# A change to a kernel

A Trainium2 kernel in raw Bass. Each change is traced through the code before it is run; then its result is given, and at the end why.

## The inputs

From the reference program:

~~~python
kernel_name = 'mk_gnn_preln_d2_gnn_r32_6b7f76'
~~~

The reference program's inputs, by name, type and shape:

~~~text
x: float32 [50000, 128]
src: int32 [50000]
dst: int32 [50000]
edge_weight: float32 [50000]
L0_gnn_W_lin: float32 [128, 128]
L0_gnn_Wf1: float32 [50, 128]
L0_gnn_bf1: float32 [128]
L0_gnn_Wf2: float32 [128, 128]
L0_gnn_bf2: float32 [128]
L0_gnn_Wm1: float32 [128, 128]
L0_gnn_bm1: float32 [128]
L0_gnn_Wm2: float32 [128, 128]
L0_gnn_bm2: float32 [128]
L1_gnn_W_self: float32 [128, 128]
L1_gnn_b_self: float32 [128]
L1_gnn_W_neigh: float32 [128, 128]
L1_gnn_b_neigh: float32 [128]
~~~

## The kernel

This version passes the check below. Parts that the changes do not touch are left out, as marked.

~~~python
from contextlib import ExitStack
import numpy as np
import concourse.bass as bass
from concourse import mybir
N_ROWS = 50000
C = 128
P = 128
QT = 4
QROWS = QT * P
QUADS = -(-N_ROWS // QROWS)
ROWS = QUADS * QROWS
TABLE_ROWS = ROWS + P
# ... lines 13 to 15 left out
BASIS_AT = (0, 64)
TILES = QUADS * QT
# ... lines 18 to 21 left out
UT = 2 * QT
UNITS = ROWS // (UT * P)
AHEAD = 2
LAG = 18
BIN = 2 * P
BINS = ROWS // BIN
BTILES = 3
BCAP = BTILES * P
RW = C + 2
# ... lines 31 to 36 stand in the diff
KEPT_FROM = KEEP_AT - 11
KEPT = QUADS - KEPT_FROM
HI, LO = -(-ROWS // 4096), 32
ZEROS = 2 * CHAINS * UT * W2
TOP = 40.0
LOG2 = 0.6931471805599453
# ... lines 43 to 68 left out
def there(q):
    return not isinstance(q, int) or 0 <= q < QUADS
# ... lines 71 to 89 left out
def over_slots(eng, step):
# ... lines 91 to 96 left out
    at = KEPT_FROM // 4
# ... lines 98 to 107 left out
def gnn_kernel(nc, ins, out_dram):
# ... lines 109 to 112 left out
    with ExitStack() as ctx:
# ... lines 114 to 130 left out
        cols = sb("cols", [P, 16])
# ... lines 132 to 139 left out
        bf2 = sb("bf2", [P, C])
        bm2 = sb("bm2", [P, C])
        bself = sb("bself", [P, C])
        bneigh = sb("bneigh", [P, C])
        weights = [(ident, "ident"), (lower, "lower"), (cols, "cols"), (wlin, "wlin"), (wf1, "wf1"), (wf2, "wf2"),
                   (wm1, "wm1"), (wm2, "wm2"), (wself, "wself"), (wneigh, "wneigh")]
        rows = [(bf2, "bf2"), (bm2, "bm2"), (bself, "bself"), (bneigh, "bneigh")]
        weights_loaded = sem("weights_loaded")
# ... lines 148 to 150 left out
        psum = ctx.enter_context(nc.psum_tensor("psum", [P, 8, 512], f32))
        bank = [psum[:, k, :] for k in range(8)]
# ... lines 153 to 159 left out
        third, quarter = consts[:, 3 * P:3 * P + 3], consts[:, 3 * P + 3:3 * P + 7]
# ... lines 161 to 163 left out
        firsts = sb("firsts", [P, TILES])
        first_row = sb("first_row", [1, TILES], i32)
        start_row = sb("start_row", [1, HI * LO], i32)
        flag = sb("flag", [1, 1], i32)
        bin_row = sb("bin_row", [1, BINS], i32)
        pos = sb("pos", [P, TILES], i32)
        reach = sb("reach", [P, TILES // 2, WT])
        bias3 = sb("bias3", [P, 4, QROWS], bf16)
        ones3 = sb("ones3", [P, P], bf16)
# ... lines 173 to 179 stand in the diff
        weights += [(src_cols, "src_cols")]
        def row_values(row, at, n, high):
            return nc.values_load_multi_w_load_instructions(
                row[0:1, bass.ds(at, n)], engines=[mybir.EngineType.SP], min_val=0, max_val=high,
                skip_runtime_bounds_check_because="sums of counts and sorted indices, each at most the number of rows")[1]
# ... lines 185 to 202 left out
        with ExitStack() as sems:
            def s0(name):
                return ctx.enter_context(nc.semaphore("s0_" + name))
# ... lines 206 to 216 left out
            cur = sems.enter_context(nc.sbuf_tensor("cur", [P, TILES], i32))
            nxt = sems.enter_context(nc.sbuf_tensor("nxt", [P, TILES], i32))
            ends = sems.enter_context(nc.sbuf_tensor("ends", [P, 2, TILES], i32))
            curf = sems.enter_context(nc.sbuf_tensor("curf", [P, TILES], f32))
            nxtf = sems.enter_context(nc.sbuf_tensor("nxtf", [P, TILES], f32))
            lastf = sems.enter_context(nc.sbuf_tensor("lastf", [P, TILES], f32))
            bad = sems.enter_context(nc.sbuf_tensor("bad", [P, TILES], f32))
            hi_lo = sems.enter_context(nc.sbuf_tensor("hi_lo", [P, 2, TILES], i32))
            hi_lof = sems.enter_context(nc.sbuf_tensor("hi_lof", [P, 2, TILES], f32))
            hot_hi = sems.enter_context(nc.sbuf_tensor("hot_hi", [P, TILES, HI], mybir.dt.float8e4))
            hot_lo = sems.enter_context(nc.sbuf_tensor("hot_lo", [P, TILES, LO], mybir.dt.float8e4))
# ... lines 228 to 235 left out
            part = sems.enter_context(nc.sbuf_tensor("part", [P, 12, C], f32))
            partb = sems.enter_context(nc.sbuf_tensor("partb", [P, 12, C], bf16))
            bins = sems.enter_context(nc.sbuf_tensor("bins", [P, TILES], i32))
            binf = sems.enter_context(nc.sbuf_tensor("binf", [P, TILES], f32))
            onehot = sems.enter_context(nc.sbuf_tensor("onehot", [P, PAIRS, 2 * BINS], mybir.dt.float8e4))
            tri_b = sems.enter_context(nc.sbuf_tensor("tri_b", [P, P], bf16))
            ends2_b = sems.enter_context(nc.sbuf_tensor("ends2_b", [P, 2 * P], bf16))
            prefix_b = sems.enter_context(nc.sbuf_tensor("prefix_b", [P, P], bf16))
            select = sems.enter_context(nc.sbuf_tensor("select", [P, GROUP, P], bf16))
            pair_counts = sems.enter_context(nc.sbuf_tensor("pair_counts", [P, GROUPS, 2, BINS], f32))
            pair_sums = sems.enter_context(nc.sbuf_tensor("pair_sums", [P, GROUPS, BINS], bf16))
            total = sems.enter_context(nc.sbuf_tensor("total", [P, BINS], f32))
            running = sems.enter_context(nc.sbuf_tensor("running", [P, BINS], f32))
            bin_start = sems.enter_context(nc.sbuf_tensor("bin_start", [P, BINS], f32))
            over = sems.enter_context(nc.sbuf_tensor("over", [P, BINS], f32))
            base = sems.enter_context(nc.sbuf_tensor("base", [P, GROUPS, 2, BINS], i32))
            base_parts = sems.enter_context(nc.sbuf_tensor("base_parts", [P, GROUPS, 2, BINS], i32))
            base_b = sems.enter_context(nc.sbuf_tensor("base_b", [P, GROUPS, 2, BINS], bf16))
            posf = sems.enter_context(nc.sbuf_tensor("posf", [P, TILES], f32))
            onehots, select_ready, pairs_counted = s0("onehots"), s0("select_ready"), s0("pairs_counted")
            counts_taken, totals_ready, prefix_ready = s0("counts_taken"), s0("totals_ready"), s0("prefix_ready")
            base_ready, ranked, rank_taken, tri_ready = s0("base_ready"), s0("ranked"), s0("rank_taken"), s0("tri_ready")
            dst_loaded, hots_ready, counted4, by4_ready = s0("dst_loaded"), s0("hots_ready"), s0("counted4"), s0("by4_ready")
# ... lines 259 to 264 stand in the diff
            def _(sp):
                for t, a in ((cur[:], ins["dst_flat"][0:ROWS].rearrange("(p t) -> p t", p=P)),
                             (nxt[:], ins["dst_flat"][1:ROWS + 1].rearrange("(p t) -> p t", p=P)),
                             (ends[:, 0, :], ins["tile_first"].partition_broadcast(P)),
                             (ends[:, 1, :], ins["tile_last"].partition_broadcast(P)),
                             (first_row[0:1, :], ins["tile_first"].unsqueeze(0))):
                    sp.dma_start(t, a).then_inc(dst_loaded, 16)
                sp.dma_start(consts[:], ins["consts"]).then_inc(consts_loaded, 16)
                for t, name in weights:
                    sp.dma_start(t[:], ins[name]).then_inc(weights_loaded, 16)
                for t, name in rows:
                    sp.dma_start(t[:], ins[name].partition_broadcast(P)).then_inc(weights_loaded, 16)
# ... lines 277 to 283 left out
                sp.dma_start(start_row[0:1, :], off_dram.unsqueeze(0)).then_inc(starts_in, 16)
                sp.wait_ge(starts_in, 16)
                sp.wait_ge(pads_set, 16 * 3)
                sp.wait_ge(weights_loaded, 16 * (len(weights) + len(rows)))
            @block.vector
            def _(dve):
                done = [0]
                def link(ins_):
                    done[0] += 1
                    ins_.then_inc(chain, 1)
                    dve.wait_ge(chain, done[0])
# ... lines 295 to 309 left out
                nc.vector.tensor_tensor(hot_lo[:], iota[:, 0:LO].unsqueeze(1).broadcast_to([P, TILES, LO]),
                                        hi_lof[:, 1, :].unsqueeze(2).broadcast_to([P, TILES, LO]), ALU.is_equal, saturate=False).then_inc(hots_ready, 1)
                dve.wait_ge(weights_loaded, 16 * (len(weights) + len(rows)))
                nc.vector.tensor_copy(ends2_b[:], ends2[:])
                nc.vector.tensor_copy(prefix_b[:], prefix[:])
                nc.vector.tensor_copy(tri_b[:], tri[:]).then_inc(tri_ready, 1)
# ... lines 316 to 318 left out
                for k in range(CHUNKS):
                    nc.vector.tensor_tensor(onehot[:].rearrange("p r (h b) -> p (r h) b", h=2)[:, k * per:(k + 1) * per, :],
                                            iota4[:, 0:BINS].unsqueeze(1).broadcast_to([P, per, BINS]),
                                            binf[:, k * per:(k + 1) * per].unsqueeze(2).broadcast_to([P, per, BINS]), ALU.is_equal, saturate=False).then_inc(onehots, 1)
# ... lines 323 to 327 left out
                        nc.vector.tensor_scalar(reach[half, :, w], firsts[half, :].rearrange("p (g h) -> p h g", h=2)[:, h, :],
                                                iota3[half, w:w + 1], None, ALU.add)
                link(nc.vector.tensor_tensor(bad[:], curf[:], nxtf[:], ALU.is_gt))
                link(nc.vector.tensor_reduce(out=violations[:, 0:1], in_=bad[:], axis=AX.X, op=ALU.add))
                link(nc.vector.tensor_tensor(bad[:], lastf[:], firsts[:], ALU.subtract))
                link(nc.vector.tensor_scalar(curf[:], bad[:], float(SPAN - 1), None, ALU.is_gt))
# ... lines 334 to 353 stand in the diff
                dve.wait_ge(counted4, 1)
                link(nc.vector.tensor_copy(by4[:], bank[0][:, 0:4 * HI]))
                link(nc.vector.tensor_scalar(count_cols[:, 0, :], by4[:, 0:HI], quarter[:, 0:1], None, ALU.mult))
                for a in range(1, 4):
                    last = nc.vector.scalar_tensor_tensor(out=count_cols[:, a, :], in0=by4[:, a * HI:(a + 1) * HI], scalar=quarter[:, a:a + 1],
                                                          in1=count_cols[:, a - 1, :], op0=ALU.mult, op1=ALU.add)
# ... lines 360 to 363 left out
                nc.vector.tensor_copy(per_hi[0:HI, :], bank[1][0:HI, 0:LO]).then_inc(per_hi_ready, 1)
                link(nc.vector.tensor_scalar(too_many[:, 0, :], bank[2][0:HI, 0:LO], float(SPAN), None, ALU.is_gt))
# ... lines 366 to 370 left out
                link(nc.vector.tensor_copy(pair_counts[:].rearrange("p g h b -> p g (h b)"), psum[:, 4:8, 0:2 * BINS]))
                nc.vector.tensor_tensor(pair_sums[:], pair_counts[:, :, 0, :], pair_counts[:, :, 1, :], ALU.add).then_inc(counts_taken, 1)
                dve.wait_ge(totals_ready, 1)
                link(nc.vector.tensor_copy(total[:], bank[1][:, 0:BINS]))
                link(nc.vector.tensor_tensor_scan(running[:], ones[:, 0:1].broadcast_to([P, BINS]), total[:], 0.0, ALU.mult, ALU.add))
                link(nc.vector.tensor_tensor(bin_start[:], running[:], total[:], ALU.subtract))
                nc.vector.tensor_copy(bin_row[0:1, :], bin_start[0:1, :])
                link(nc.vector.tensor_scalar(over[:], total[:], float(BCAP), None, ALU.is_gt))
                link(nc.vector.tensor_reduce(out=violations[:, 5:6], in_=over[:], axis=AX.X, op=ALU.add))
                dve.wait_ge(prefix_ready, 1)
                link(nc.vector.tensor_tensor(base[:, :, 0, :], psum[:, 4:8, 0:BINS], bin_start[:].unsqueeze(1).broadcast_to([P, GROUPS, BINS]), ALU.add))
                link(nc.vector.tensor_tensor(base[:, :, 1, :], base[:, :, 0, :], pair_counts[:, :, 0, :], ALU.add))
# ... lines 383 to 400 stand in the diff
                for q in range(QUADS):
                    last = nc.tensor.matmul(bank[0][:, 0:4 * HI], hot_lo[:, QT * q:QT * q + QT, :].rearrange("p t l -> p (t l)"),
                                            hot_hi[:, QT * q:QT * q + QT, :].rearrange("p t h -> p (t h)"), start=(q == 0), stop=(q == QUADS - 1))
                last.then_inc(counted4, 1)
                pe.wait_ge(tri_ready, 1)
                per = PAIRS // CHUNKS
                for r in range(PAIRS):
# ... lines 408 to 410 left out
                    last = nc.tensor.matmul(bank[4 + g][:, 0:2 * BINS], ends2_b[:, GROUP - 1 - j:GROUP - 1 - j + P], onehot[:, r, :],
                                            start=(j == 0), stop=(j == GROUP - 1 or r == PAIRS - 1))
# ... lines 413 to 416 left out
                nc.tensor.matmul(bank[2][0:HI, 0:LO], counts_by_block, eye32, start=True, stop=True).then_inc(sums_ready, 1)
                nc.tensor.matmul(bank[3][0:HI, 0:LO], counts_by_block, upper32, start=True, stop=False)
                pe.wait_ge(per_hi_ready, 1)
                nc.tensor.matmul(bank[3][0:HI, 0:LO], upper_hi[:, 0:HI], per_hi[:], start=False, stop=True).then_inc(starts_summed, 1)
                pe.wait_ge(counts_taken, 1)
                pe.wait_ge(per_hi_ready, 1)
                for g in range(GROUPS):
                    last = nc.tensor.matmul(bank[1][:, 0:BINS], ones3[0:GROUP, :], pair_sums[0:GROUP, g, :], start=(g == 0), stop=(g == GROUPS - 1))
                last.then_inc(totals_ready, 1)
                for g in range(GROUPS):
                    last = nc.tensor.matmul(bank[4 + g][:, 0:BINS], prefix_b[0:GROUP, :], pair_sums[0:GROUP, g, :], start=True, stop=(g == 0))
                    for earlier in range(g):
                        last = nc.tensor.matmul(bank[4 + g][:, 0:BINS], ones3[0:GROUP, :], pair_sums[0:GROUP, earlier, :], start=False, stop=(earlier == g - 1))
# ... lines 430 to 448 stand in the diff
        xg = sb("xg", [P, 2, QT, C])
        stats = sb("stats", [P, QT, 6])
        mv = sb("mv", [P, QT, 2])
        ve = sb("ve", [P, QT])
        lnv = sb("lnv", [P, QT])
# ... lines 454 to 486 left out
        with nc.If(unfit == 0), ExitStack() as fast:
# ... lines 488 to 490 left out
            with ExitStack() as sems:
# ... lines 492 to 517 left out
                n_rel, n_hot, n_agg, n_aggT = sa("n_rel"), sa("n_hot"), sa("n_agg"), sa("n_aggT")
# ... lines 519 to 525 left out
                x_hot, x_sum, x_src, x_pos, x_rows = sa("x_hot"), sa("x_sum"), sa("x_src"), sa("x_pos"), sa("x_rows")
                x_ones = sa("x_ones")
                u_ps, turn_ps, proj_ps, filt_ps, _, _, nu_ps, node_ps = bank
# ... lines 529 to 541 left out
                def _(sp):
# ... lines 543 to 621 left out
                def _(pool):
# ... lines 623 to 630 left out
                    def scatter(q, par):
                        pool.wait_ge(x_rows, q + 1)
# ... lines 633 to 649 left out
                def _(dve):
                    def take_src(q, par):
                        nc.vector.tensor_copy(srcs[:, par, :], src_cols[:, bass.ds(QT * q, QT)]).then_inc(src_ready, 1)
                    def row_stats(source, stats_, done):
                        for t in range(QT):
                            last = nc.vector.bn_stats(out=stats_[:, t, :], in_=source[:, t, :])
                        last.then_inc(done, 1)
                    def row_aggr(q, stats_, mv_, has_stats, done):
# ... lines 658 to 661 left out
                        last.then_inc(done, 1)
                    def square_root(q, root, out, has_root, done):
                        dve.wait_ge(has_root, q + 1)
                        nc.vector.tensor_tensor(out, root, root, ALU.mult).then_inc(done, 1)
                    def times_var(q, mv_, squared_root, out, has_square, done):
                        dve.wait_ge(has_square, q + 1)
                        nc.vector.scalar_tensor_tensor(out=out, in0=mv_[:, :, 1], scalar=eps, in1=squared_root,
                                                       op0=ALU.add, op1=ALU.mult).then_inc(done, 1)
                    def correction(q, ratio, out, has_ratio, done):
                        dve.wait_ge(has_ratio, q + 1)
                        nc.vector.tensor_scalar(out, ratio, -0.5, 1.5, ALU.mult, ALU.add).then_inc(done, 1)
                    def inverse_root(q, factor, root, out, has_factor, used, done):
# ... lines 674 to 676 left out
                        nc.vector.tensor_tensor(out, factor, root, ALU.mult).then_inc(done, 1)
                    def mean_shift(q, mv_, rstd_, out, has_rstd, done):
                        dve.wait_ge(has_rstd, q + 1)
                        nc.vector.scalar_tensor_tensor(out=out, in0=mv_[:, :, 0], scalar=minus_one, in1=rstd_,
                                                       op0=ALU.mult, op1=ALU.mult).then_inc(done, 1)
                    def soften(q, ups, low, l, out, has_l, used, done):
                        dve.wait_ge(has_l, q + 1)
                        wait_used(dve, used, q, 1)
                        nc.vector.scalar_tensor_tensor(out=out, in0=ups, scalar=low, in1=l, op0=ALU.add, op1=ALU.max).then_inc(done, 1)
# ... lines 686 to 689 left out
                    def message(q, par):
                        dve.wait_ge(e_proj, q + 1)
                        dve.wait_ge(e_filter_sb, q + 1)
                        nc.vector.tensor_tensor(msgw[:, par, :, 0:C], proj_ps[:].rearrange("p (t c) -> p t c", t=QT),
                                                efs[:].rearrange("p (t c) -> p t c", t=QT), ALU.mult).then_inc(e_msg, 1)
                    def window_dst(j, par):
                        dve.wait_ge(win_loaded[par], half_count(j, par, 64))
                        nc.vector.tensor_scalar(rel[:], win[:, par, :, :, C], qhalf[:, bass.ds(j, 1)], None, ALU.subtract).then_inc(n_rel, 1)
                    def one_hots(j, par):
                        dve.wait_ge(n_rel, j + 1)
                        wait_used(dve, n_agg, j, 2)
                        nc.vector.tensor_tensor(hot[:, par, :, :, :], by_half(iota4[:])[:, 0, :, :].unsqueeze(2).broadcast_to([P, 2, WT, P]),
                                                rel[:].unsqueeze(3).broadcast_to([P, 2, WT, P]), ALU.is_equal).then_inc(n_hot, 1)
# ... lines 703 to 719 left out
                    def edge_hots(q, par):
                        dve.wait_ge(x_keys[par], half_count(q, par, 32))
                        wait_used(dve, x_sum, q, 2)
                        nc.vector.tensor_tensor(hotT[:, par, :, :, :], dst_keys[:, par, :].rearrange("p (g e) -> p g e", g=2).unsqueeze(2).broadcast_to([P, 2, WT, P]),
                                                reach[:, bass.ds(2 * q, 2), :].unsqueeze(3).broadcast_to([P, 2, WT, P]), ALU.is_equal).then_inc(x_hot, 1)
                    def row_keys(q, par):
# ... lines 726 to 728 left out
                        nc.vector.tensor_copy(posq[:, par, :], pos[:, bass.ds(QT * q, QT)]).then_inc(x_pos, 1)
                    def step(s, even, odd, pair, slot, late):
# ... lines 731 to 769 left out
                        if there(s):
                            dve.wait_ge(gathered[even], half_count(s, even, 64))
# ... lines 772 to 789 left out
                def _(act):
                    coef = 1.0 / (2.0 * float(CENTERS[1] - CENTERS[0]) ** 2)
                    half = cols[:, 4:5]
                    def make_basis(j, slot):
                        act.wait_ge(ew_loaded, 32 * j + 32)
                        nc.scalar.activation(distance, ew[:, 0, :], ACT.Square, bias=negc).then_inc(squared, 1)
# ... lines 796 to 799 left out
                    def clamp(q, ups, high, c, has_u, done):
                        act.wait_ge(has_u, q + 1)
                        nc.scalar.activation(c, ups, ACT.Relu, bias=high, scale=-1.0).then_inc(done, 1)
                    def exponential(q, c, e, has_c, done):
                        act.wait_ge(has_c, q + 1)
                        nc.scalar.activation(e, c, ACT.Exp, bias=top, scale=-1.0).then_inc(done, 1)
                    def logarithm(q, e, l, has_e, soft, done):
                        act.wait_ge(has_e, q + 1)
                        wait_used(act, soft, q, 1)
                        nc.scalar.activation(l, e, ACT.Ln, bias=half, scale=0.5).then_inc(done, 1)
                    def log_var(q, mv_, l, has_var, done):
                        act.wait_ge(has_var, q + 1)
                        nc.scalar.activation(l, mv_[:, :, 1], ACT.Ln, bias=eps).then_inc(done, 1)
                    def first_root(q, l, out, has_ln, used, done):
                        act.wait_ge(has_ln, q + 1)
                        wait_used(act, used, q, 1)
                        nc.scalar.activation(out, l, ACT.Exp, scale=-0.5).then_inc(done, 1)
                    def norm_relu(source, rstd_, shift_, out, done):
                        for t in range(QT):
                            last = nc.scalar.activation(out[:, t, :], source[:, t, :], ACT.Relu, bias=shift_[:, t:t + 1], scale=rstd_[:, t:t + 1])
                        last.then_inc(done, 1)
                    def evacuate(q, out, ps, ready, used, done, func=ACT.Copy):
                        act.wait_ge(ready, q + 1)
                        wait_used(act, used, q, 1)
                        nc.scalar.activation(out, ps, func).then_inc(done, 1)
# ... lines 825 to 829 left out
                    def rows_out(q, par):
# ... lines 831 to 834 left out
                        nc.scalar.activation(row_out[:, par, :, 0:C].rearrange("p (g h) c -> p h g c", h=2), tiles_ps(rows_at), ACT.Copy).then_inc(x_rows, 1)
# ... lines 836 to 875 left out
                def _(pe):
                    def product(q, ps, left, weights_, b, has_left, used, done):
# ... lines 878 to 884 left out
                        last.then_inc(done, 1)
                    def turn(source, done):
                        for t in range(QT):
                            last = nc.tensor.transpose(turn_ps[:, t * P:(t + 1) * P], source[:, t, :], ident[:])
                        last.then_inc(done, 1)
                    def filter_up(q, par, pair, slot):
                        pe.wait_ge(basis_ready, pair + 1)
                        wait_used(pe, e_soft, q, 1)
                        at = BASIS_AT[par]
                        nc.tensor.matmul(u_ps[:], wf1[at:at + BASIS, :], basis[at:at + BASIS, slot, :], start=True, stop=True).then_inc(e_u, 1)
                    def block_sums(j, par):
                        pe.wait_ge(n_hot, j + 1)
                        pe.wait_ge(win_loaded[par], half_count(j, par, 64))
                        wait_used(pe, n_aggT, j, 1)
# ... lines 899 to 904 left out
                    def edge_rows(q, par):
                        pe.wait_ge(x_hot, q + 1)
                        pe.wait_ge(x_win[par], half_count(q, par, 64))
                        wait_used(pe, x_rows, q, 1)
                        for g in range(2):
                            for w in range(WT):
                                for h in range(2):
                                    last = nc.tensor.matmul(tile_ps(rows_at, 2 * g + h), hotT[half_of(h), par, g, w, :], hwin[half_of(h), par, g, w, :],
                                                            start=(w == 0), stop=(w == WT - 1))
                        last.then_inc(x_sum, 1)
                    def step(s, even, odd, pair, slot, late):
                        if there(s - 11):
                            wait_used(pe, n_hn, s - 11, 1)
                            if at_first(s - 11, 1):
# ... lines 919 to 937 stand in the diff
                                pe.wait_ge(n_x1, s - 9 + 1)
                            product(s - 11, neigh_ps, nhT, wneigh, 3, n_hT, n_hn, n_neigh)
                        if there(s - 10):
                            pe.wait_ge(n_norm, s - 10 + 1)
                            if there(s - 2):
# ... lines 943 to 955 left out
            with ExitStack() as sems:
# ... lines 957 to 979 left out
                def _(sp):
                    def load(q, slot, turn, late):
                        if not at_first(q, 4):
                            sp.wait_ge(f_sum, q - 3)
                            hold(sp, sp_passed)
                        for b, start in enumerate(row_values(bin_row, 2 * q, 2, ROWS)):
                            sp.dma_start(bin_rows[:, slot, b, :, :].rearrange("p w c -> p (w c)"),
                                         row_dram[bass.ds(start, BCAP), :].rearrange("(p w) c -> p (w c)", p=P)).then_inc(rows_loaded[slot], 16)
                        if kept(q, late):
                            return
                        if not at_first(q, 4):
                            sp.wait_ge(f_out, q - 3)
                            hold(sp, sp_passed)
                        sp.dma_start(row_of(y_rows, slot), quad_rows(y_dram, q, C)).then_inc(y_loaded[slot], 16)
                    over_slots(sp, load)
                @block.vector
                def _(dve):
                    def one_hots(q, slot, turn, par):
                        dve.wait_ge(rows_loaded[slot], 32 * turn + 32)
                        wait_used(dve, f_hot, q, 1)
                        nc.vector.tensor_scalar(bin_rel[:], bin_rows[:, slot, :, :, C + 1], qbase[:, bass.ds(q, 1)], None, ALU.subtract).then_inc(f_rel, 1)
                        dve.wait_ge(f_rel, q + 1)
                        wait_used(dve, f_sum, q, 2)
                        nc.vector.tensor_tensor(bin_hot[:, par, :, :, :], iota4[:].rearrange("p (b n) -> p b n", b=2).unsqueeze(2).broadcast_to([P, 2, BTILES, BIN]),
                                                bin_rel[:].unsqueeze(3).broadcast_to([P, 2, BTILES, BIN]), ALU.is_equal).then_inc(f_hot, 1)
                    def weights_of(q, slot):
                        dve.wait_ge(f_sum, q + 1)
                        wait_used(dve, f_rc, q, 1)
                        nc.vector.tensor_scalar(caps[:], sums_of(slot)[:, :, :, C], 1.0, None, ALU.max).then_inc(f_cap, 1)
                        dve.wait_ge(f_cap, q + 1)
                        wait_used(dve, f_mean, q, 4)
                        nc.vector.reciprocal(inverse[:, slot, :, :], caps[:]).then_inc(f_rc, 1)
                    def step(q, slot, turn, late):
                        one_hots(q, slot, turn, slot % 2)
                        if not at_first(q, 1):
                            weights_of(q - 1, (slot + 3) % 4)
                    over_slots(dve, step)
                    weights_of(QUADS - 1, (QUADS - 1) % 4)
                @block.tensor
                def _(pe):
                    def step(q, slot, turn, late):
                        pe.wait_ge(f_hot, q + 1)
                        wait_used(pe, f_mean, q, 4)
                        for b in range(2):
                            for h in range(2):
                                for w in range(BTILES):
                                    last = nc.tensor.matmul(bank[2 * slot + b][:, h * MW:(h + 1) * MW], bin_hot[:, slot % 2, b, w, h * P:(h + 1) * P],
                                                            bin_rows[:, slot, b, w, 0:MW], start=(w == 0), stop=(w == BTILES - 1))
                        last.then_inc(f_sum, 1)
                    over_slots(pe, step)
                @block.scalar
                def _(act):
                    def store(q, slot):
                        act.wait_ge(f_out, q + 1)
                        act.dma_start(tiles_of(out_dram, q, C), of_slot(finals, slot)).then_inc(stored[slot], 16)
                    def step(q, slot, turn, late):
                        act.wait_ge(f_rc, q + 1)
                        wait_used(act, f_out, q, 4)
                        for t in range(QT):
                            last = nc.scalar.activation(of_slot(means, slot)[:, t, :], sums_of(slot)[:, t // 2, t % 2, 0:C], ACT.Identity,
                                                        scale=inverse[:, slot, t // 2, t % 2:t % 2 + 1])
                        last.then_inc(f_mean, 1)
                        if not at_first(q, 1):
                            store(q - 1, (slot + 3) % 4)
                    over_slots(act, step)
                    store(QUADS - 1, (QUADS - 1) % 4)
                    for n in range(4):
                        act.wait_ge(stored[n], 16 * (-(-(QUADS - n) // 4)))
                @block.gpsimd
                def _(pool):
                    def step(q, slot, turn, late):
                        keeps = kept(q, late)
                        pool.wait_ge(f_mean, q + 1)
                        if not keeps:
                            pool.wait_ge(y_loaded[slot], 16 * turn + 16)
                        if not at_first(q, 4):
                            pool.wait_ge(stored[slot], 16 * turn)
                        nc.gpsimd.tensor_tensor(row_of(finals, slot), row_of(means, slot), kept_rows(q) if keeps else row_of(y_rows, slot), ALU.add).then_inc(f_out, 1)
                    over_slots(pool, step)
        with nc.Else(), ExitStack() as general:
# ... lines 1060 to 1074 left out
            with nc.Block() as block:
                @block.vector
                def _(dve):
                    nc.vector.memset(zeros[:], 0.0).then_inc(blank, 1)
                @block.sync
                def _(sp):
                    sp.wait_ge(blank, 1)
                    n = 0
                    for table in agg1:
                        for out, m in zero_parts(table, C, TABLE_ROWS):
                            sp.dma_start(out, zeros[:, 0:m]).then_inc(zeroed1, 16)
                            n += 16
                    for table in agg2:
                        for out, m in zero_parts(table, W2, TABLE_ROWS):
                            sp.dma_start(out, zeros[:, 0:m]).then_inc(zeroed1, 16)
                            n += 16
                    sp.wait_ge(zeroed1, n)
            with ExitStack() as sems:
# ... lines 1093 to 1112 left out
                def _(sp):
# ... lines 1114 to 1123 left out
                    def pair(j, n):
# ... lines 1125 to 1150 left out
                def _(pool):
# ... lines 1152 to 1184 left out
                def _(dve):
# ... lines 1186 to 1198 left out
                    def normalise(q, par):
                        dve.wait_ge(r0_ready, q + 1)
                        nc.vector.tensor_tensor(r1[:], r0[:], r0[:], ALU.mult).then_inc(r1_ready, 1)
                        dve.wait_ge(r1_ready, q + 1)
                        nc.vector.tensor_tensor(r2[:], r1[:], ve[:], ALU.mult).then_inc(r2_ready, 1)
                        dve.wait_ge(r2_ready, q + 1)
                        nc.vector.tensor_scalar(r3[:], r2[:], -0.5, 1.5, ALU.mult, ALU.add).then_inc(r3_ready, 1)
                        dve.wait_ge(r3_ready, q + 1)
                        nc.vector.tensor_tensor(rstd[:], r3[:], r0[:], ALU.mult).then_inc(rstd_ready, 1)
# ... lines 1208 to 1213 left out
                    def keys(q, par):
# ... lines 1215 to 1229 left out
                        nc.vector.tensor_scalar(spare[:, par, :], before[:, par, :], 1.0, dump, ALU.min, ALU.mult).then_inc(spare_ready, 1)
# ... lines 1231 to 1271 left out
                def _(act):
# ... lines 1273 to 1330 left out
                def _(pe):
                    def filter_up(q, par):
                        pe.wait_ge(basis_ready, half_count(q, par, 2) // 2 if isinstance(q, int) else pair_of[0])
                        wait_used(pe, posu_ready, q, 1)
                        wait_used(pe, absu_ready, q, 1)
                        at = BASIS_AT[par]
                        nc.tensor.matmul(u_ps[:], wf1[at:at + BASIS, :], basis[at:at + BASIS, 0, :],
                                         start=True, stop=True).then_inc(u_ready, 1)
# ... lines 1339 to 1384 left out
            with ExitStack() as sems:
# ... lines 1386 to 1400 left out
                def _(sp):
                    def load(q, par):
                        wait_used(sp, agg_ready, q, 2)
                        hold(sp, sp_passed)
                        wait_used(sp, xb_ready, q, 2)
                        hold(sp, sp_passed)
                        for k in range(CHAINS):
                            sp.dma_start(agg_in(k, par), quad_rows(agg1[k], q, C)).then_inc(loaded[par], 16)
                        sp.dma_start(flat(nx, par), quad_rows(ins["x"], q, C)).then_inc(loaded[par], 16)
                    over_quads(sp, load)
                @block.gpsimd
                def _(pool):
# ... lines 1413 to 1434 left out
                def _(dve):
# ... lines 1436 to 1496 left out
                def _(act):
# ... lines 1498 to 1502 left out
                    def softplus(q):
                        act.wait_ge(posu_ready, q + 1)
                        wait_used(act, eu_ready, q, 1)
                        nc.scalar.activation(absu[:], u_ps[:], ACT.Abs, bias=bm1).then_inc(absu_ready, 1)
# ... lines 1507 to 1510 left out
                        nc.scalar.activation(lu[:], eu[:], ACT.Ln, scale=0.5, bias=half).then_inc(lu_ready, 1)
# ... lines 1512 to 1514 left out
                    def step(q, par):
# ... lines 1516 to 1526 left out
                        nc.scalar.activation(hT[:], xT_ps[:], ACT.Relu).then_inc(hT_ready, 1)
# ... lines 1528 to 1535 left out
                def _(pe):
# ... lines 1537 to 1570 left out
            with ExitStack() as sems:
# ... lines 1572 to 1583 left out
                def _(sp):
                    def load(q, par):
                        if not (isinstance(q, int) and q < 2):
                            sp.wait_ge(gathered[par], half_count(q, par, 64) - 64)
                        hold(sp, sp_passed)
                        wait_used(sp, idxf_ready, q, 2)
                        hold(sp, sp_passed)
                        sp.dma_start(idx[:, par, :, :].rearrange("p a t -> p (a t)"), ins["edge_cols"][q, :, :]).then_inc(idx_loaded[par], 16)
                        wait_used(sp, same_ready, q, 2)
                        hold(sp, sp_passed)
                        sp.dma_start(key_rows[:, par, :], ins["src_rows"][q, :].partition_broadcast(P)).then_inc(keys_loaded[par], 16)
                    over_quads(sp, load)
                @block.gpsimd
                def _(pool):
# ... lines 1598 to 1631 left out
                def _(dve):
                    def step(q, par):
# ... lines 1634 to 1648 left out
                        nc.vector.tensor_scalar(spare[:, par, :], before[:, par, :], 1.0, dump, ALU.min, ALU.mult).then_inc(spare_ready, 1)
# ... lines 1650 to 1660 left out
                def _(pe):
                    def sums(q, par):
                        pe.wait_ge(gathered[par], half_count(q, par, 64))
                        pe.wait_ge(same_ready, q + 1)
                        wait_used(pe, sT_ready, q, 1)
                        for t in range(QT):
                            last = nc.tensor.matmul(sumT_ps[:, t * P:(t + 1) * P], xg[:, par, t, :], same[:, par, t, :], start=True, stop=True)
                        last.then_inc(sumT_ready, 1)
                        pe.wait_ge(sT_ready, q + 1)
                        wait_used(pe, comb_ready, q, 1)
                        for t in range(QT):
                            last = nc.tensor.matmul(neigh_ps[:, t * P:(t + 1) * P], hT[:, t * P:(t + 1) * P], wneigh[:], start=True, stop=True)
                        last.then_inc(neigh_ready, 1)
                    over_quads(pe, sums)
                @block.scalar
                def _(act):
                    def step(q, par):
                        act.wait_ge(sumT_ready, q + 1)
                        wait_used(act, neigh_ready, q, 1)
                        nc.scalar.activation(hT[:], sumT_ps[:], ACT.Copy).then_inc(sT_ready, 1)
                        act.wait_ge(neigh_ready, q + 1)
                        if not (isinstance(q, int) and q < 2):
                            for k in range(CHAINS):
                                act.wait_ge(added[k], 32 * (q - 1))
                        nc.scalar.activation(comb[:, par, :, 0:C], neigh_ps[:].rearrange("p (t c) -> p t c", t=QT), ACT.Copy).then_inc(comb_ready, 1)
                    over_quads(act, step)
            with ExitStack() as sems:
# ... lines 1688 to 1694 left out
                def _(sp):
                    def load(u, par):
                        wait_used(sp, n2_agg, u, 2)
                        hold(sp, sp_passed)
                        for k in range(CHAINS):
                            sp.dma_start(tables_in[:, par, k, :], unit_rows(agg2[k], u)).then_inc(n2_loaded[par], 16)
                        wait_used(sp, n2_yb, u, 2)
                        hold(sp, sp_passed)
                        sp.dma_start(y_in[par], unit_rows(y_dram, u)).then_inc(n2_loaded[par], 16)
                    over_units(sp, load)
                @block.gpsimd
                def _(pool):
                    def step(u, par):
                        pool.wait_ge(n2_loaded[par], half_count(u, par, 48))
                        wait_used(pool, n2_out, u, 2)
                        nc.gpsimd.tensor_tensor(sums[:, par, :], tables_in[:, par, 0, :], tables_in[:, par, 1, :], ALU.add).then_inc(n2_agg, 1)
                    over_units(pool, step)
                @block.vector
                def _(dve):
                    def step(u, par):
                        rows = sums[:, par, :].rearrange("p (t c) -> p t c", t=UT)
                        dve.wait_ge(n2_agg, u + 1)
                        nc.vector.tensor_scalar(cm[:, par, :], rows[:, :, C], 1.0, None, ALU.min).then_inc(cm_ready, 1)
                        nc.vector.tensor_scalar(capped_counts[:, par, :], rows[:, :, C], 1.0, None, ALU.max).then_inc(capped, 1)
# ... lines 1719 to 1724 left out
                        for t in range(UT):
                            at = slice(t * C, (t + 1) * C)
# ... lines 1727 to 1730 left out
                        for t in range(UT):
                            at = slice(t * C, (t + 1) * C)
# ... lines 1733 to 1737 left out
                def _(act):
                    def step(u, par):
                        act.wait_ge(n2_out, u + 1)
                        act.dma_start(unit_rows(out_dram, u), rows_out[par]).then_inc(n2_stored[par], 16)
                    over_units(act, step)
                    act.wait_ge(n2_stored[0], 16 * (UNITS // 2 + 1))
                    act.wait_ge(n2_stored[1], 16 * (UNITS // 2))
CENTERS = (np.arange(BASIS, dtype=np.float32) / np.float32(BASIS - 1)) * np.float32(5.0)
def kernel(x, src, dst, edge_weight, L0_gnn_W_lin, L0_gnn_Wf1, L0_gnn_bf1, L0_gnn_Wf2, L0_gnn_bf2, L0_gnn_Wm1, L0_gnn_bm1,
# ... lines 1747 to 1757 left out
    cols = np.zeros((P, 16), np.float32)
    for at in BASIS_AT:
        cols[at:at + BASIS, 0] = -CENTERS
    cols[:, 1] = ROWS + np.arange(P)
    cols[:, 2] = np.asarray(L0_gnn_bf1)
    cols[:, 3] = np.asarray(L0_gnn_bm1)
    cols[:, 4] = 0.5
# ... lines 1765 to 1770 stand in the diff
    consts = np.zeros((P, 4 * P), np.float32)
    p32, c32, b = np.arange(P)[:, None] % 32, np.arange(32)[None], 32 * np.arange(HI)[:, None] + np.arange(LO)[None]
    consts[:, 0:P] = np.arange(P)
    consts[:, P:2 * P] = 1.0
    consts[:, 2 * P:2 * P + 32] = p32 == c32
# ... lines 1776 to 1826 left out
~~~

## The check

Each version is built for the chip and then run in the instruction-level simulator with its race detector on. The run must end, and the outputs must be finite and agree with the reference within bounds. A version can fail by a data race, a semaphore race, a deadlock, NaN or inf, wrong values, a read of memory that it has not written, or a refusal by the build. The simulator fills memory that was never written with NaN and refuses most reads of bytes that still belong to an earlier tile. The race detector takes semaphore waits and drains, with what follows from them, as order. Queue order serves between TensorE's matmuls and transposes, except in the row-tile case below; on another engine it does not order a compute instruction's write after an earlier compute instruction's read, whatever the distance. It also counts as data races, when nothing orders them, two engines on one PSUM bank and 32-partition quadrant, reads included; two matmuls from different row tiles of one tiling mode into one bank and quadrant; and two Pool instructions in which different Q7 cores both read or both write the same 16 partitions, the cores being counted from each operand's start partition. A wait on an engine's compute instruction covers its earlier compute instructions. Most reads of SBUF or PSUM bytes last written under another tensor's name are refused, padding included.

## Change 1, to the kernel above

~~~diff
--- before.py
+++ after.py
@@ -31,6 +31,7 @@
 PAIRS = TILES // 2
 GROUP = 64
 GROUPS = -(-PAIRS // GROUP)
+DVE_PAIRS = PAIRS - PAIRS // 3
 CHUNKS = 14
 MARK = 65536.0
 KEEP_AT = 72
@@ -173,7 +174,7 @@
         iota4 = sb("iota4", [P, QROWS])
         weights += [(qbase, "qbase"), (qhalf, "qhalf"), (iota4, "iota4")]
         bf1_top, bf1_low, bm1_top, bm1_low = (cols[:, k:k + 1] for k in (5, 6, 7, 8))
-        top, eps, minus_one = (cols[:, k:k + 1] for k in (9, 10, 11))
+        top, eps, minus_one, unmark = (cols[:, k:k + 1] for k in (9, 10, 11, 12))
         src_cols = sb("src_cols", [P, TILES], i32)
         src_f = sb("src_f", [P, TILES])
         dst_f = sb("dst_f", [P, TILES])
@@ -259,6 +260,7 @@
             sums_ready, per_hi_ready, starts_summed, starts_ready = s0("sums_ready"), s0("per_hi_ready"), s0("starts_summed"), s0("starts_ready")
             violated_ready, total_ready, flag_ready = s0("violated_ready"), s0("total_ready"), s0("flag_ready")
             consts_loaded = s0("consts_loaded")
+            pool_chain, keys_split, act_ranked, act_taken = s0("pool_chain"), s0("keys_split"), s0("act_ranked"), s0("act_taken")
             starts_out, starts_in, pads_set, chain = s0("starts_out"), s0("starts_in"), s0("pads_set"), s0("chain")
             block = sems.enter_context(nc.Block())
             @block.sync
@@ -334,20 +336,6 @@
                 link(nc.vector.tensor_reduce(out=violations[:, 1:2], in_=curf[:], axis=AX.X, op=ALU.add))
                 nc.vector.tensor_copy(src_f[:], src_nat[:])
                 nc.vector.tensor_copy(dst_f[:], dst_cols[:])
-                for k, b in enumerate((bf2, bm2, bself, bneigh)):
-                    link(nc.vector.tensor_copy(partb[:, 3 * k, :], b[:]))
-                    link(nc.vector.tensor_copy(part[:, 3 * k, :], partb[:, 3 * k, :]))
-                    link(nc.vector.tensor_tensor(part[:, 3 * k + 1, :], b[:], part[:, 3 * k, :], ALU.subtract))
-                    link(nc.vector.tensor_copy(partb[:, 3 * k + 1, :], part[:, 3 * k + 1, :]))
-                    link(nc.vector.tensor_copy(part[:, 3 * k + 2, :], partb[:, 3 * k + 1, :]))
-                    link(nc.vector.tensor_tensor(part[:, 3 * k + 2, :], part[:, 3 * k + 1, :], part[:, 3 * k + 2, :], ALU.subtract))
-                    link(nc.vector.tensor_copy(part[:, 3 * k + 1, :], partb[:, 3 * k + 1, :]))
-                    link(nc.vector.tensor_scalar(part[:, 3 * k, :], part[:, 3 * k, :], third[:, 0:1], None, ALU.mult))
-                    link(nc.vector.scalar_tensor_tensor(out=part[:, 3 * k, :], in0=part[:, 3 * k + 1, :], scalar=third[:, 1:2],
-                                                        in1=part[:, 3 * k, :], op0=ALU.mult, op1=ALU.add))
-                    link(nc.vector.scalar_tensor_tensor(out=part[:, 3 * k, :], in0=part[:, 3 * k + 2, :], scalar=third[:, 2:3],
-                                                        in1=part[:, 3 * k, :], op0=ALU.mult, op1=ALU.add))
-                    nc.vector.tensor_copy(bias3[:, k, :].rearrange("p (t c) -> p t c", t=QT), part[:, 3 * k, :].unsqueeze(1).broadcast_to([P, QT, C]))
                 for k, b in enumerate((bf1, bm1)):
                     nc.vector.tensor_scalar(cols[:, 5 + 2 * k:6 + 2 * k], b, -1.0, TOP, ALU.mult, ALU.add)
                     link(nc.vector.tensor_scalar(cols[:, 6 + 2 * k:7 + 2 * k], b, -LOG2, None, ALU.add))
@@ -383,18 +371,42 @@
                 nc.vector.tensor_scalar(base_parts[0:GROUP], base[0:GROUP], 8, None, ALU.logical_shift_right)
                 link(nc.vector.tensor_scalar(base_parts[GROUP:P], base[GROUP:P], 255, None, ALU.bitwise_and))
                 nc.vector.tensor_copy(base_b[:], base_parts[:]).then_inc(base_ready, 1)
-                for r in range(PAIRS):
+                for r in range(DVE_PAIRS):
                     dve.wait_ge(ranked, r + 1)
-                    last = nc.vector.tensor_reduce(out=posf[:, 2 * r:2 * r + 2], in_=bank[r % 4][:, 0:2 * BINS].rearrange("p (h b) -> p h b", h=2),
+                    last = nc.vector.tensor_reduce(out=posf[:, 2 * r:2 * r + 2], in_=bank[r % 2][:, 0:2 * BINS].rearrange("p (h b) -> p h b", h=2),
                                                    axis=AX.X, op=ALU.max)
                     last.then_inc(rank_taken, 1)
-                dve.wait_ge(rank_taken, PAIRS)
-                nc.vector.tensor_scalar(pos[:], posf[:], -MARK, None, ALU.add)
+                dve.wait_ge(rank_taken, DVE_PAIRS)
+                nc.vector.tensor_scalar(pos[:, 0:2 * DVE_PAIRS], posf[:, 0:2 * DVE_PAIRS], -MARK, None, ALU.add)
+                dve.wait_ge(act_taken, PAIRS - DVE_PAIRS)
+                nc.vector.tensor_copy(pos[:, 2 * DVE_PAIRS:TILES], posf[:, 2 * DVE_PAIRS:TILES])
                 link(nc.vector.tensor_tensor(too_many[:, 1, :], startf[:], last_start[0:HI, :], ALU.is_gt))
                 link(nc.vector.tensor_reduce(out=violations[0:HI, 3:4], in_=too_many[:, 1, :], axis=AX.X, op=ALU.add))
                 nc.vector.tensor_reduce(out=violated[:], in_=violations[:], axis=AX.X, op=ALU.add).then_inc(violated_ready, 1)
                 dve.wait_ge(total_ready, 1)
                 nc.vector.tensor_copy(flag[0:1, 0:1], bank[4][0:1, 0:1]).then_inc(flag_ready, 1)
+            @block.gpsimd
+            def _(pool):
+                done = [0]
+                def link(ins_):
+                    done[0] += 1
+                    ins_.then_inc(pool_chain, 1)
+                    pool.wait_ge(pool_chain, done[0])
+                pool.wait_ge(weights_loaded, 16 * (len(weights) + len(rows)))
+                for k, b in enumerate((bf2, bm2, bself, bneigh)):
+                    link(nc.gpsimd.tensor_copy(partb[:, 3 * k, :], b[:]))
+                    link(nc.gpsimd.tensor_copy(part[:, 3 * k, :], partb[:, 3 * k, :]))
+                    link(nc.gpsimd.tensor_tensor(part[:, 3 * k + 1, :], b[:], part[:, 3 * k, :], ALU.subtract))
+                    link(nc.gpsimd.tensor_copy(partb[:, 3 * k + 1, :], part[:, 3 * k + 1, :]))
+                    link(nc.gpsimd.tensor_copy(part[:, 3 * k + 2, :], partb[:, 3 * k + 1, :]))
+                    link(nc.gpsimd.tensor_tensor(part[:, 3 * k + 2, :], part[:, 3 * k + 1, :], part[:, 3 * k + 2, :], ALU.subtract))
+                    link(nc.gpsimd.tensor_copy(part[:, 3 * k + 1, :], partb[:, 3 * k + 1, :]))
+                    link(nc.gpsimd.tensor_scalar(part[:, 3 * k, :], part[:, 3 * k, :], third[:, 0:1], None, ALU.mult))
+                    link(nc.gpsimd.tensor_scalar(part[:, 3 * k + 1, :], part[:, 3 * k + 1, :], third[:, 1:2], None, ALU.mult))
+                    link(nc.gpsimd.tensor_tensor(part[:, 3 * k, :], part[:, 3 * k, :], part[:, 3 * k + 1, :], ALU.add))
+                    link(nc.gpsimd.tensor_scalar(part[:, 3 * k + 2, :], part[:, 3 * k + 2, :], third[:, 2:3], None, ALU.mult))
+                    link(nc.gpsimd.tensor_tensor(part[:, 3 * k, :], part[:, 3 * k, :], part[:, 3 * k + 2, :], ALU.add))
+                    nc.gpsimd.tensor_copy(bias3[:, k, :].rearrange("p (t c) -> p t c", t=QT), part[:, 3 * k, :].unsqueeze(1).broadcast_to([P, QT, C]))
             @block.tensor
             def _(pe):
                 pe.wait_ge(hots_ready, 1)
@@ -430,19 +442,36 @@
                 last.then_inc(prefix_ready, 1)
                 pe.wait_ge(base_ready, 1)
                 pe.wait_ge(select_ready, 1)
-                for r in range(PAIRS):
+                def rank(r, at, done):
                     g, j = r // GROUP, r % GROUP
-                    if r >= 4:
-                        pe.wait_ge(rank_taken, r - 3)
-                    nc.tensor.matmul(bank[r % 4][:, 0:2 * BINS], tri_b[:], onehot[:, r, :], start=True, stop=False)
-                    nc.tensor.matmul(bank[r % 4][:, 0:2 * BINS], select[:, j, :], base_b[:, g, :, :].rearrange("p h b -> p (h b)"),
-                                     start=False, stop=True).then_inc(ranked, 1)
+                    nc.tensor.matmul(bank[at][:, 0:2 * BINS], tri_b[:], onehot[:, r, :], start=True, stop=False)
+                    nc.tensor.matmul(bank[at][:, 0:2 * BINS], select[:, j, :], base_b[:, g, :, :].rearrange("p h b -> p (h b)"),
+                                     start=False, stop=True).then_inc(done, 1)
+                for n in range(PAIRS):
+                    if n % 3 < 2 and n // 3 * 2 + n % 3 < DVE_PAIRS:
+                        r = n // 3 * 2 + n % 3
+                        if r >= 2:
+                            pe.wait_ge(rank_taken, r - 1)
+                        rank(r, r % 2, ranked)
+                    else:
+                        m = n // 3
+                        if m >= 2:
+                            pe.wait_ge(act_taken, m - 1)
+                        rank(DVE_PAIRS + m, 2 + m % 2, act_ranked)
                 pe.wait_ge(violated_ready, 1)
                 nc.tensor.matmul(bank[4][0:1, 0:1], violated[:], ones[:, 0:1], start=True, stop=True).then_inc(total_ready, 1)
             @block.scalar
             def _(act):
                 act.wait_ge(weights_loaded, 16 * (len(weights) + len(rows)))
                 nc.scalar.activation(select[:], sel[:].unsqueeze(2).broadcast_to([P, GROUP, P]), ACT.Copy).then_inc(select_ready, 1)
+                for m in range(PAIRS - DVE_PAIRS):
+                    r = DVE_PAIRS + m
+                    act.wait_ge(act_ranked, m + 1)
+                    for h in range(2):
+                        counts_of = bank[2 + m % 2][:, h * BINS:(h + 1) * BINS]
+                        last = nc.scalar.activation(counts_of, counts_of, ACT.Relu, bias=unmark,
+                                                    accum_out=posf[:, 2 * r + h:2 * r + h + 1])
+                    last.then_inc(act_taken, 1)
         ew = sb("ew", [P, 2, QROWS])
         basis = sb("basis", [P, 2, QROWS])
         junk = sb("junk", [P, QT, P])
@@ -919,19 +948,23 @@
                                 pe.wait_ge(n_x1, s - 10 + 1)
                             product(s - 11, self_ps, nhT, wself, 2, n_hT, n_y, n_self)
                         if there(s - 8):
+                            if there(s - 18):
+                                pe.wait_ge(x_rows, s - 18 + 1)
                             block_sums(s - 8, even)
-                        if there(s):
-                            filter_up(s, even, pair, slot)
                         if there(s - 9):
                             if there(s - 11):
                                 pe.wait_ge(n_y, s - 11 + 1)
                             product(s - 9, mlp_ps, nsu, wm2, 1, n_soft, n_x1, n_mlp)
+                        if there(s - 17):
+                            if there(s - 8):
+                                pe.wait_ge(n_aggT, s - 8 + 1)
+                            edge_rows(s - 17, odd)
                         if there(s - 8):
                             pe.wait_ge(n_aggT, s - 8 + 1)
                             wait_used(pe, n_soft, s - 8, 1)
                             nc.tensor.matmul(nu_ps[:], wm1[:], aggs[:], start=True, stop=True).then_inc(n_u, 1)
-                        if there(s - 17):
-                            edge_rows(s - 17, odd)
+                        if there(s):
+                            filter_up(s, even, pair, slot)
                         if there(s - 11):
                             pe.wait_ge(n_y, s - 11 + 1)
                             if there(s - 9):
@@ -1765,6 +1798,7 @@
     cols[:, 9] = TOP
     cols[:, 10] = LN_EPS
     cols[:, 11] = -1.0
+    cols[:, 12] = -MARK
     wf1 = np.zeros((P, C), np.float32)
     for at in BASIS_AT:
         wf1[at:at + BASIS] = np.asarray(L0_gnn_Wf1)
~~~

### Trace

1. The hunks in order:
 - `DVE_PAIRS = PAIRS - PAIRS // 3`: a new constant.
 - `unmark` names `cols[:, 12:13]`.
 - Four new semaphores: `pool_chain`, `keys_split`, `act_ranked`, `act_taken`.
 - The DVE loop that splits four biases into `part`/`partb` and fills `bias3` is removed.
 - The DVE rank loop shrinks to `DVE_PAIRS` and uses banks 0 and 1. `pos` is written in two parts.
 - A new gpsimd program does the bias split, reading `bf2, bm2, bself, bneigh` and `third`, and writing `part`, `partb`, `bias3`.
 - PE ranks alternate between DVE (banks 0, 1) and ACT (banks 2, 3).
 - ACT gains a Relu with `accum_out` into `posf`, in place in banks 2 and 3.
 - The PE pipeline step is reordered: `edge_rows` is earlier, `filter_up` is later, and two waits are added.
 - The host sets `cols[:, 12] = -MARK`.

2. Rank split counts. QUADS = ceil(50000/512) = 98, ROWS = 50176, TILES = 392, PAIRS = 196, BINS = 196. DVE_PAIRS = 196 - 65 = 131, leaving 65 pairs for ACT. PE loop: n=0 gives r=0, n=1 gives r=1, n=2 gives m=0; n=3 gives r=2. A middle trip, n=98: 98//3 = 32, remainder 2, so m=32. n=194 gives m=64 and n=195 gives r=130, which is below 131. So r covers 0..130 and m covers 0..64, in increasing order. Closed.

3. Rank banks. For r=2, `pe.wait_ge(rank_taken, r - 1)` waits for 1, the reduce of r=0, the previous user of bank 0. For r=130 it waits for 129, the reduce of r=128. For m=2 the wait is `act_taken` >= 1, the reader of m=0 in bank 2; m=64 waits for 63. ACT waits `act_ranked` >= m+1 and DVE waits `ranked` >= r+1, each semaphore having one producer. ACT and DVE never share a bank here. Width 392 fp32 fits 512. The first users of banks 0..3 stand after `pe.wait_ge(base_ready, 1)`, behind the DVE reads of banks 0 to 2 shown earlier in its program. The earlier reader of bank 3 is left out, but the old loop also entered bank 3 behind this same wait. No cycle: ACT waits only on PE, and PE only on pairs already issued.

4. Does Relu plus sum equal max minus MARK? The reduce followed by `-MARK` implies that a row's own bin holds MARK plus its position. Other bins hold at most about 50176 plus a small count, below 65536, so Relu makes them 0 and the sum is the position. All values lie below 2^24 and are exact in fp32. The Trainium skill states that ACTIVATE takes a `[P,1]` bias, PSUM operands and an accumulator output that sums along the free dim. The output is fp32 in PSUM, which is legal for ScalarE. `cols` has 16 columns, so index 12 exists, and ACT waits `weights_loaded` before reading it. The in-place write is retired before PE's overwrite through `act_taken`, whose increment is on the second half and covers the first.

5. `posf` to `pos`. DVE waits `rank_taken` >= 131 for columns 0..261, then `act_taken` >= 65 for columns 262..391. Each column has one writer. The int conversion is as before for DVE and a plain copy for ACT. Closed.

6. The new Pool program: operand legality. `tensor_copy`, `tensor_tensor` and `tensor_scalar` are all on SBUF, with no PSUM operand. All operands start at partition 0, so Q7 cores keep their own partitions. `link` puts a wait on `pool_chain` after each step. The unlinked `bias3` copy reads `part[:, 3k]`; the next trip writes rows 3(k+1) and up, so it does not overlap.

7. The new Pool program: who writes what it reads? The biases come from `rows`, whose DMAs increment `weights_loaded`, and Pool waits for the full count. `third` is `consts[:, 3 * P:3 * P + 3]`. Its bytes come from `sp.dma_start(consts[:], ins["consts"]).then_inc(consts_loaded, 16)`. Is there a wait on `consts_loaded` on Pool? Its only wait on a load is `pool.wait_ge(weights_loaded, 16 * (len(weights) + len(rows)))`; `pool_chain` is raised by Pool alone.

8. Could order follow indirectly? SP issues the `consts` DMA, then the weight DMAs, with no wait printed between them. The weight completions therefore do not follow the `consts` completion by any semaphore. The Trainium skill says of DMA that completion is not FIFO per issuing engine, and that a later DMA's full count says nothing about an earlier one's other engines. The `consts` load is not among the DMAs counted in the wait: it raises its own semaphore.

9. Could another engine carry it? When the split ran on DVE it followed DVE's own earlier use of `iota`; DVE's wait on `consts_loaded` would stand in the left-out lines 295 to 309. PE reads constants after `hots_ready`, raised by DVE. Pool waits on neither DVE nor PE. ACT reads `sel` after only `weights_loaded`, but its definition is left out; DVE also waits `weights_loaded` just before `ends2`, `prefix` and `tri`, which suggests that the ranking constants are a loaded weight. So the move left behind the wait that ordered `third`.

10. The failing access is `nc.gpsimd.tensor_scalar(part[:, 3 * k, :], part[:, 3 * k, :], third[:, 0:1], None, ALU.mult)` at k=0. It reads bytes that the DMA writes, and nothing orders the two. In simulated time the earlier DMA has probably landed, so values need not be NaN, but the order is still absent.

11. Removed DVE lines: the block's links also covered `src_f` and `dst_f`. The following `link` on the `cols` low columns still puts a later wait on DVE, covering both copies. No semaphore count is hard-coded, as `done[0]` counts links.

12. The PE pipeline step. `edge_rows(s - 17)` keeps its wait for `x_rows` of s-18, and its new wait for `n_aggT` of s-8 follows `block_sums(s - 8)`. `filter_up(s)` now stands behind `n_aggT` of s-8. Whether ACT evacuates that before it waits on `e_u` of s depends on left-out ACT lines, so a deadlock can be neither shown nor excluded. This phase comes after the setup block in any case.

13. Weighing. The rank split closes by its waits. The unordered read of `third` on Pool is in the first block, is present on every schedule, and precedes any question about the reordered pipeline. The forecast is a data race on `consts` between the load and the Pool engine.

Verdict before the run: it fails with a data race (chance of passing: 10 in 100).

### Result

The version passed the check. It also gave the right result on a Trainium2 chip.

## Why change 1 passed

A near version failed with a data race:

~~~text
PsumBankConflict: PSUM bank conflict (core 0): Activation READ(psum) and the earlier PE WRITE(psum) both use PSUM bank 4, partitions 0-31, and nothing orders them: the earlier instruction is PE instruction #1199 and engine Activation is only synchronized with PE instructions through #1188.
Prior Instruction I-12371 :  PE Matmult out=[dt.float32@psum_set+2432:[[4096, 128], [1, 128]]] in=[dt.float32@hwin_set+640:[[1536, 64], [1, 128]], dt.float32@hotT_set+640:[[1536, 64], [1, 128]]] start_tensor_calc=False stop_tensor_calc=True tile_size=(64, 128) tile_position=(0, 0) 
[cut]
~~~

From that version to this one:

~~~diff
--- before.py
+++ after.py
@@ -949,11 +949,15 @@
                             product(s - 11, self_ps, nhT, wself, 2, n_hT, n_y, n_self)
                         if there(s - 8):
+                            if there(s - 18):
+                                pe.wait_ge(x_rows, s - 18 + 1)
                             block_sums(s - 8, even)
-                        if there(s - 17):
-                            edge_rows(s - 17, odd)
                         if there(s - 9):
                             if there(s - 11):
                                 pe.wait_ge(n_y, s - 11 + 1)
                             product(s - 9, mlp_ps, nsu, wm2, 1, n_soft, n_x1, n_mlp)
+                        if there(s - 17):
+                            if there(s - 8):
+                                pe.wait_ge(n_aggT, s - 8 + 1)
+                            edge_rows(s - 17, odd)
                         if there(s - 8):
                             pe.wait_ge(n_aggT, s - 8 + 1)
~~~

The easiest place to break was the PE step. `edge_rows(s - 17, odd)` now runs before the `nu_ps` matmul, whose `pe.wait_ge(n_aggT, s - 8 + 1)` used to stand in front of it. The new copy of that wait directly before `edge_rows` restores the order.

The near version called `edge_rows` straight after `block_sums`, with neither new wait. Its message names a PE write with `hotT` and `hwin` operands, which is the `edge_rows` matmul, in PSUM bank 4. Offset 2432 is 4 × 512 + 384, which agrees. The Activation read was synchronized with PE only through #1188, eleven instructions before #1199. The reader is likely the evacuation of the block sums: it waits for the `block_sums` matmuls, not for `edge_rows`, and its completion would be `n_aggT`. The added `x_rows` wait names the opposite turn, `block_sums` against the row evacuation, but the kernel before the change has `block_sums` in the same place without that wait and passes the check.

The deciding rule comes from the message and the Trainium skill: two engines may not use one bank and quadrant unordered, reads included.

Pool's read of `third` also holds. By the skill, a DMA's semaphore increment lands only after every earlier write of its SDMA engine. `consts` and later 128-partition weight loads use all 16 engines, so the full `weights_loaded` count covers `consts`.

The trace in hindsight. Step 8 went wrong and carried steps 9, 10 and 13; step 7 is right that Pool has no wait on `consts_loaded`. It applied the skill's warning about a k = 1 DMA behind a k = 16 DMA without counting k. `sp.dma_start(consts[:], ins["consts"])` fills 128 partitions, so k = 16, and among the later `weights` loads are full 128-partition tiles such as `cols` and `iota4`, also k = 16. Each engine's strongly ordered increment for such a load follows that engine's share of `consts`, and `weights_loaded` is awaited in full. A separate semaphore for `consts` does not undo this.

Step 12 looked at the moved matmuls only for deadlock. It never asked which bank `edge_rows` shares with an Activation read, though `pe.wait_ge(n_aggT, s - 8 + 1)` printed directly before `edge_rows` pointed at a guard being carried along with the move. In the kernel before the change that guard was the wait before the `nu_ps` matmul.

To carry over. When a matmul group moves ahead of a wait on PE, check which bank reader that wait ordered and whether the wait moves too. When a read relies on a later DMA's full count, work out k for both DMAs before calling it unordered.
